# A change to a kernel

A Trainium2 kernel in raw Bass. Each change is traced through the code before it is run; then its result is given, and at the end why.

## The kernel

This version passes the check below.

~~~python
from contextlib import ExitStack
import concourse.bass as bass
from concourse import mybir
F32 = mybir.dt.float32
F32R = mybir.dt.float32r
I32 = mybir.dt.int32
ALU = mybir.AluOpType
ACT = mybir.ActivationFunctionType
AXX = mybir.AxisListType.X
P = 128
TOK = 512
LANG_BIAS = 5.0
SCALING = 2.0
DMA_INC = 16
class Count:
    def __init__(self, sem, step=1):
        self.sem, self.step, self.value = sem, step, 0
    def next(self):
        self.value += self.step
        return (self.sem, self.value)
    def mark(self):
        return (self.sem, self.value)
class Queue:
    def __init__(self):
        self.items = []
    def wait(self, *marks):
        for sem, value in marks:
            self.items.append(lambda e, sem=sem, value=value: e.wait_ge(sem, value))
    def do(self, emit, count=None):
        if count is None:
            self.items.append(emit)
            return None
        mark = count.next()
        self.items.append(lambda e: emit(e).then_inc(count.sem, count.step))
        return mark
    def replay(self, engine):
        for item in self.items:
            item(engine)
def build(nc, x, slots, langs, w0, b0, ab_table, w_gate, w_up, w_down, wb1, rhs2, ra1, b2t, b1, out):
    n_tiles, KC, _, _ = x.shape
    D = KC * P
    DFF = w_gate.shape[2]
    FCH = [min(P, DFF - j) for j in range(0, DFF, P)]
    NF = len(FCH)
    n_batch = slots.shape[0] * slots.shape[1]
    SEQ = n_tiles * TOK // n_batch
    R = 16
    GB = P // R
    GT = GB * SEQ
    NG = TOK // GT
    E = P // R
    LH = E + E * R
    TC = TOK // P
    n_lang_cols = n_tiles * TC
    at = [(nc.sbuf_base + 31) // 32 * 32]
    def region(nbytes):
        start = at[0]
        at[0] += (nbytes + 31) // 32 * 32
        return start
    def sb(name, shape, dt, offset):
        return nc.alloc_sbuf_tensor_at(name, [P] + list(shape), dt, offset=offset)
    W = 4
    GU = [4 * KC * f * W for f in FCH]
    gu_region = region(sum(GU))
    work_region = region(57344)
    act_region = region(2 * 2 * KC * TOK * W)
    raw_region = region(2 * KC * TOK * W)
    res_region = region(KC * TOK * W)
    stage_region = region(2 * TOK * W)
    const_region = at[0]
    act_hi = [sb(f"act_hi{s}", [KC, TOK], F32R, act_region + s * 2 * KC * TOK * W) for s in range(2)]
    act_lo = [sb(f"act_lo{s}", [KC, TOK], F32R, act_region + (2 * s + 1) * KC * TOK * W) for s in range(2)]
    raw = [sb(f"raw{s}", [KC, TOK], F32, raw_region + s * KC * TOK * W) for s in range(2)]
    res = [sb(f"res{m}", [TOK], F32, res_region + m * TOK * W) for m in range(KC)]
    stage = [sb(f"stage{s}", [TOK], F32, stage_region + s * TOK * W) for s in range(2)]
    gu_at = [gu_region + sum(GU[:j]) for j in range(NF)]
    gu_w = [sb(f"gate_up{j}", [4, KC, FCH[j]], F32R, gu_at[j]) for j in range(NF)]
    o = [work_region]
    def work(name, shape, dt):
        n = W
        for s in shape:
            n *= s
        h = sb(name, shape, dt, o[0])
        o[0] += (n + 31) // 32 * 32
        return h
    ab = [work(f"ab{g}", [2 * D], F32) for g in range(NG)]
    a_hi = work("a_hi", [NG, KC, P], F32R)
    a_lo = work("a_lo", [NG, KC, P], F32R)
    w0_hi = work("w0_hi", [KC, D], F32R)
    w0_lo = work("w0_lo", [KC, D], F32R)
    b_hi = [work(f"b_hi{s}", [NG, D], F32R) for s in range(2)]
    b_lo = [work(f"b_lo{s}", [NG, D], F32R) for s in range(2)]
    lh_hi = [work(f"lh_hi{s}", [TOK], F32R) for s in range(2)]
    lh_lo = [work(f"lh_lo{s}", [TOK], F32R) for s in range(2)]
    assert o[0] <= work_region + 57344
    w0_raw = sb("w0_raw", [KC, D], F32, res_region)
    c_out = [sb(f"c_out{s}", [TOK], F32, res_region + s * TOK * W) for s in range(2)]
    h_masked = sb("h_masked", [TOK], F32, res_region + 2 * TOK * W)
    o[0] = work_region
    s_buf = [work(f"s_buf{s}", [TOK], F32) for s in range(2)]
    h_hi = [work(f"h_hi{s}", [TOK], F32R) for s in range(2)]
    h_lo = [work(f"h_lo{s}", [TOK], F32R) for s in range(2)]
    down_at = o[0]
    down_hi = [work(f"down_hi{j}", [D], F32R) for j in range(NF)]
    down_lo = [work(f"down_lo{j}", [D], F32R) for j in range(NF)]
    assert o[0] <= work_region + 57344
    o[0] = gu_region
    wb1_sb = work("wb1", [KC, D + E * R], F32)
    rhs2_sb = work("rhs2", [KC, D + LH], F32)
    ra1_sb = work("ra1", [KC, LH], F32)
    b2_raw = work("b2_raw", [D], F32)
    m2_hi = work("m2_hi", [KC + 1, D], F32R)
    m2_lo = work("m2_lo", [KC + 1, D], F32R)
    ra2 = work("ra2", [KC + 1, LH], F32)
    b2_hi = work("b2_hi", [D], F32R)
    b2_lo = work("b2_lo", [D], F32R)
    GU_FREE = 7
    assert o[0] <= gu_at[GU_FREE]
    o[0] = gu_at[GU_FREE]
    lh = [work(f"lh{i}", [TC, LH], F32) for i in range(2)]
    hg = [work(f"hg{i}", [TC, E, R], F32) for i in range(2)]
    hg1t = work("hg1t", [TOK], F32)
    hg1_hi = [work(f"hg1_hi{s}", [TOK], F32R) for s in range(2)]
    hg1_lo = [work(f"hg1_lo{s}", [TOK], F32R) for s in range(2)]
    logit = work("logit", [TC, E], F32)
    top = work("top", [TC], F32)
    diff = work("diff", [TC, E], F32)
    expo = work("expo", [TC, E], F32)
    z_sum = work("z_sum", [TC], F32)
    z_inv = work("z_inv", [TC], F32)
    prob = work("prob", [TC, E], F32)
    greater = work("greater", [TC, E, E], F32)
    equal = work("equal", [TC, E, E], F32)
    rank = work("rank", [TC, E], F32)
    picked = work("picked", [TC, E], F32)
    p_sum = work("p_sum", [TC], F32)
    p_inv = work("p_inv", [TC], F32)
    gate = work("gate", [TC, E], F32)
    assert o[0] <= gu_region + sum(GU)
    o[0] = down_at
    raw.append(work("raw2", [KC, TOK], F32))
    hg2_hi = work("hg2_hi", [TOK], F32R)
    hg2_lo = work("hg2_lo", [TOK], F32R)
    o[0] = const_region
    ident = work("ident", [P], F32)
    own_batch = work("own_batch", [GT], F32)
    before = work("before", [E, E], F32)
    expert_i = work("expert_i", [E], I32)
    expert_f = work("expert_f", [E], F32)
    b0_sb = work("b0", [KC], F32)
    b1_sb = work("b1", [KC], F32)
    part_i = work("part_i", [1], I32)
    r_i = work("r_i", [1], I32)
    r_f = work("r_f", [1], F32)
    slot_i = work("slot_i", [n_batch // GB], I32)
    row_i = work("row_i", [n_batch // GB], I32)
    lang_i = work("lang_i", [n_lang_cols], I32)
    lang_f = work("lang_f", [n_lang_cols], F32)
    lang_hot = work("lang_hot", [n_lang_cols, E], F32)
    acc = [nc.alloc_psum_tensor(f"acc{m}", [P, TOK], F32) for m in range(KC)]
    ring = [nc.alloc_psum_tensor(f"ring{i}", [P, TOK], F32) for i in range(4)]
    c_dram = nc.dram_tensor("c_scratch", list(x.shape), F32, kind="Internal").ap()
    x2_dram = nc.dram_tensor("x2_scratch", list(x.shape), F32, kind="Internal").ap()
    def count(name, step=1):
        return Count(nc.alloc_semaphore(name), step)
    def dma_count(name):
        return count(name, DMA_INC)
    raw_in = [[dma_count(f"raw_in{s}_{k}") for k in range(KC)] for s in range(3)]
    res_in = [dma_count(f"res_in{m}") for m in range(KC)]
    res_out = [dma_count(f"res_out{m}") for m in range(KC)]
    w0_in = [dma_count(f"w0_in{k}") for k in range(KC)]
    stage_in = [dma_count(f"stage_in{s}") for s in range(2)]
    ab_in = [dma_count(f"ab_in{g}") for g in range(NG)]
    c_stored = [dma_count(f"c_stored{s}") for s in range(2)]
    slots_in = dma_count("slots_in")
    small_in = dma_count("small_in")
    late_in = [dma_count(f"late_in{i}") for i in range(4)]
    pe_acc = count("pe_acc")
    pe_ring = count("pe_ring")
    pe_down = count("pe_down")
    act_split = count("act_split")
    act_acc = count("act_acc")
    act_ring = count("act_ring")
    act_h = count("act_h")
    act_exp = count("act_exp")
    dve_split = count("dve_split")
    dve_acc = count("dve_acc")
    dve_ring = count("dve_ring")
    dve_h = count("dve_h")
    dve_chain = count("dve_chain")
    pool_const = count("pool_const")
    pool_w = count("pool_w")
    pe, act, dve, pool, sp = Queue(), Queue(), Queue(), Queue(), Queue()
    acc_free = [None] * KC
    ring_free = [None] * 4
    turn = [0]
    def take_ring():
        b = turn[0] % 4
        turn[0] += 1
        if ring_free[b] is not None:
            pe.wait(ring_free[b])
        return b
    def take_acc(m):
        if acc_free[m] is not None:
            pe.wait(acc_free[m])
    def mm(out_ap, lhs, rhs, start, stop, cnt=None):
        return pe.do(lambda e: e.matmul(out_ap, lhs, rhs, start=start, stop=stop, skip_group_check=True), cnt)
    def mm3(out_ap, w_hi, w_lo, v_hi, v_lo, start, stop, cnt=None):
        mm(out_ap, w_hi, v_hi, start, False)
        mm(out_ap, w_hi, v_lo, False, False)
        return mm(out_ap, w_lo, v_hi, False, stop, cnt)
    def copy(q, out_ap, in_ap, cnt=None):
        return q.do(lambda e: e.activation(out_ap, in_ap, ACT.Copy), cnt)
    def tt(q, out_ap, a, b, op, cnt=None):
        return q.do(lambda e: e.tensor_tensor(out_ap, a, b, op), cnt)
    def dma(q, dst, src, cnt):
        return q.do(lambda e: e.dma_start(dst, src), cnt)
    def plain(ap):
        return ap.bitcast(F32)
    raw_free = [[], [], []]
    unit_done = {}
    loaded, halves = {}, {}
    def raw_slot(u):
        return u % 2 if u < 2 * n_tiles else (u - 2 * n_tiles) % 3
    c_store_mark, x2_store_mark = {}, {}
    def load_unit(u, k_only=None):
        s = raw_slot(u)
        phase, t = divmod(u, n_tiles)
        src = (x, c_dram, x2_dram)[phase]
        if k_only in (None, 0):
            sp.wait(*raw_free[s])
            if phase == 1:
                sp.wait(*c_store_mark[t])
            if phase == 2:
                sp.wait(*x2_store_mark[t])
            loaded[u] = [None] * KC
        for k in (range(KC) if k_only is None else [k_only]):
            loaded[u][k] = dma(sp, raw[s][:, k, :], src[t, k], raw_in[s][k])
    def split_unit(u, ks=None):
        s, h = raw_slot(u), u % 2
        for k in (range(KC) if ks is None else ks):
            act.wait(loaded[u][k])
            if k == 0 and u >= 2:
                act.wait(unit_done[u - 2])
            hi = copy(act, act_hi[h][:, k, :], raw[s][:, k, :], act_split)
            dve.wait(hi)
            lo = tt(dve, act_lo[h][:, k, :], raw[s][:, k, :], plain(act_hi[h][:, k, :]), ALU.subtract, dve_split)
            halves.setdefault(u, [None] * KC)[k] = lo
        if u < 2 * n_tiles:
            raw_free[s] = [halves[u][KC - 1]] if halves[u][KC - 1] else []
    pool.do(lambda e: e.iota(part_i[:, :], [[0, 1]], base=0, channel_multiplier=1), pool_const)
    part_ready = pool_const.mark()
    pool.do(lambda e: e.memset(ident[:, :], 0.0), pool_const)
    pool.wait(pool_const.mark())
    ident_ready = pool.do(lambda e: e.affine_select(
        out=ident[:, :], in_=ident[:, :], compare_op=ALU.not_equal, fill=1.0, base=0,
        pattern=[[-1, P]], channel_multiplier=1), pool_const)
    slot_rows = slots.unsqueeze(1).to_broadcast([GB, R, n_batch // GB])
    dma(pool, slot_i[:, :], slot_rows, slots_in)
    dve.wait(part_ready)
    dve.do(lambda e: e.tensor_single_scalar(r_i[:, :], part_i[:, :], R - 1, ALU.bitwise_and), dve_chain)
    dve.wait(dve_chain.mark())
    dve.do(lambda e: e.tensor_copy(r_f[:, :], r_i[:, :]), dve_chain)
    dve.wait(dve_chain.mark())
    dve.wait(slots_in.mark())
    rows_ready = dve.do(lambda e: e.tensor_scalar(row_i[:, :], slot_i[:, :], float(R), r_f[:, 0:1],
                                                  ALU.mult, ALU.add), dve_chain)
    ab_free = [[] for _ in range(NG)]
    ab_ready = {}
    def gather(t):
        for g in range(NG):
            pool.wait(*ab_free[g])
            if t == 0:
                pool.wait(rows_ready)
            col = NG * t + g
            ab_ready[t, g] = pool.do(lambda e, g=g, col=col: e.indirect_dma_start(
                out=ab[g][:, :], out_offset=None, in_=ab_table,
                in_offset=bass.IndirectOffsetOnAxis(ap=row_i[:, col:col + 1], axis=0)), ab_in[g])
    a_ready, b_ready, lh_ready = {}, {}, {}
    def turn_a(t):
        s = t % 2
        for g in range(NG):
            pe.wait(ab_ready[t, g])
            if t == 0:
                pe.wait(ident_ready)
            b = take_ring()
            for k in range(KC):
                done = pe.do(lambda e, b=b, g=g, k=k: e.transpose(
                    ring[b][:, k * P:(k + 1) * P], ab[g][:, k * P:(k + 1) * P], ident[:, :]),
                    pe_ring if k == KC - 1 else None)
            act.wait(done)
            hi = copy(act, a_hi[:, g, :, :], ring[b][:, :].rearrange("p (k c) -> p k c", k=KC), act_split)
            dve.wait(hi)
            a_ready[t, g] = tt(dve, a_lo[:, g, :, :], ring[b][:, :].rearrange("p (k c) -> p k c", k=KC),
                               plain(a_hi[:, g, :, :]), ALU.subtract, dve_split)
            ring_free[b] = a_ready[t, g]
            hi = copy(act, b_hi[s][:, g, :], ab[g][:, D:2 * D], act_split)
            dve.wait(hi)
            b_ready[t, g] = tt(dve, b_lo[s][:, g, :], ab[g][:, D:2 * D], plain(b_hi[s][:, g, :]),
                               ALU.subtract, dve_split)
            ab_free[g] = [done, b_ready[t, g]]
    def lora_in(t):
        u, s = t, t % 2
        b = take_ring()
        for g in range(NG):
            pe.wait(a_ready[t, g])
            for k in range(KC):
                if g == 0:
                    pe.wait(halves[u][k])
                tok = slice(g * GT, (g + 1) * GT)
                done = mm3(ring[b][:, tok], a_hi[:, g, k, :], a_lo[:, g, k, :],
                           act_hi[u % 2][:, k, tok], act_lo[u % 2][:, k, tok], k == 0, k == KC - 1,
                           pe_ring if (g, k) == (NG - 1, KC - 1) else None)
        dve.wait(done)
        if t == 0:
            dve.wait(mask_ready)
        masked = dve.do(lambda e: e.scalar_tensor_tensor(
            out=h_masked[:, :].rearrange("p (g c) -> p g c", g=NG),
            in0=ring[b][:, :].rearrange("p (g c) -> p g c", g=NG), scalar=SCALING,
            in1=own_batch[:, :].unsqueeze(1).to_broadcast([P, NG, GT]), op0=ALU.mult, op1=ALU.mult), dve_ring)
        ring_free[b] = masked
        act.wait(masked)
        hi = copy(act, lh_hi[s][:, :], h_masked[:, :], act_split)
        dve.wait(hi)
        lh_ready[t] = tt(dve, lh_lo[s][:, :], h_masked[:, :], plain(lh_hi[s][:, :]), ALU.subtract, dve_split)
    def cond_base(t, m, k):
        mm3(acc[m][:, :], w0_hi[:, k, m * P:(m + 1) * P], w0_lo[:, k, m * P:(m + 1) * P],
            act_hi[t % 2][:, k, :], act_lo[t % 2][:, k, :], k == 0, False)
    c_slot_mark = [None, None]
    def cond_lora(t, m):
        s = t % 2
        for g in range(NG):
            tok = slice(g * GT, (g + 1) * GT)
            done = mm3(acc[m][:, tok], b_hi[s][:, g, m * P:(m + 1) * P], b_lo[s][:, g, m * P:(m + 1) * P],
                       lh_hi[s][:, tok], lh_lo[s][:, tok], False, g == NG - 1,
                       pe_acc if g == NG - 1 else None)
        o_slot = m % 2
        act.wait(done)
        if c_slot_mark[o_slot] is not None:
            act.wait(c_slot_mark[o_slot])
        acc_free[m] = act.do(lambda e: e.activation(c_out[o_slot][:, :], acc[m][:, :], ACT.Identity,
                                                    bias=b0_sb[:, m:m + 1]), act_acc)
        sp.wait(acc_free[m])
        c_slot_mark[o_slot] = dma(sp, c_dram[t, m], c_out[o_slot][:, :], c_stored[o_slot])
        c_store_mark.setdefault(t, [None, None])[o_slot] = c_slot_mark[o_slot]
        return done
    stage_free = [None, None]
    stage_turn = [0]
    gu_ready, down_ready = {}, {}
    def stage_weights(pieces):
        for kind, j in pieces:
            s = stage_turn[0] % 2
            stage_turn[0] += 1
            f = FCH[j]
            if stage_free[s] is not None:
                sp.wait(stage_free[s])
            if kind == "down":
                landed = dma(sp, stage[s][0:f, :], w_down[j * P:j * P + f, :], stage_in[s])
                view, hi, lo = stage[s][0:f, :], down_hi[j][0:f, :], down_lo[j][0:f, :]
            else:
                i = 0 if kind == "gate" else 2
                view = stage[s][:, 0:KC * f].rearrange("p (k c) -> p k c", k=KC)
                landed = dma(sp, view, (w_gate if kind == "gate" else w_up)[:, :, j * P:j * P + f], stage_in[s])
                hi, lo = gu_w[j][:, i, :, :], gu_w[j][:, i + 1, :, :]
            pool.wait(landed)
            if kind == "down" and j == 0:
                pool.wait(phase_c_done)
            first = pool.do(lambda e, hi=hi, view=view: e.tensor_copy(hi, view), pool_w)
            pool.wait(first)
            second = tt(pool, lo, view, plain(hi), ALU.subtract, pool_w)
            stage_free[s] = second
            (down_ready if kind == "down" else gu_ready)[j] = second
    gu_pieces = [(kind, j) for j in range(NF) for kind in ("gate", "up")]
    for k in range(KC):
        load_unit(0, k)
        dma(sp, w0_raw[:, k, :], w0[:, k, :], w0_in[k])
    gather(0)
    pool.do(lambda e: e.memset(own_batch[:, :], 1.0), pool_const)
    mask_view = own_batch[:, :].rearrange("p (b t) -> p b t", b=GB)
    pool.wait(pool_const.mark())
    pool.do(lambda e: e.affine_select(out=mask_view, in_=mask_view, compare_op=ALU.is_ge, fill=0.0, base=0,
                                      pattern=[[-R, GB], [0, SEQ]], channel_multiplier=1), pool_const)
    pool.wait(pool_const.mark())
    mask_ready = pool.do(lambda e: e.affine_select(
        out=mask_view, in_=mask_view, compare_op=ALU.is_ge, fill=0.0, base=R - 1,
        pattern=[[R, GB], [0, SEQ]], channel_multiplier=-1), pool_const)
    pool.do(lambda e: e.memset(before[:, :, :], 1.0), pool_const)
    pool.wait(pool_const.mark())
    before_ready = pool.do(lambda e: e.affine_select(
        out=before[:, :, :], in_=before[:, :, :], compare_op=ALU.is_gt, fill=0.0, base=0,
        pattern=[[1, E], [-1, E]], channel_multiplier=0), pool_const)
    expert_ready = pool.do(lambda e: e.iota(expert_i[:, :], [[1, E]], base=0, channel_multiplier=0), pool_const)
    for k in range(KC):
        split_unit(0, [k])
        act.wait(w0_in[k].mark())
        hi = copy(act, w0_hi[:, k, :], w0_raw[:, k, :], act_split)
        dve.wait(hi)
        w0_ready = tt(dve, w0_lo[:, k, :], w0_raw[:, k, :], plain(w0_hi[:, k, :]), ALU.subtract, dve_split)
        pe.wait(halves[0][k], w0_ready)
        if k == KC - 1:
            turn_a(0)
        for m in range(KC):
            cond_base(0, m, k)
    dma(pool, b0_sb[:, :], b0, small_in)
    dma(pool, b1_sb[:, :], b1, small_in)
    lang_rows = langs.unsqueeze(1).to_broadcast([P // SEQ, SEQ, n_lang_cols])
    dma(pool, lang_i[:, :], lang_rows, small_in)
    small_ready = small_in.mark()
    act.wait(small_ready)
    load_unit(1)
    lora_in(0)
    gather(1)
    turn_a(1)
    gather(2)
    for t in range(n_tiles):
        nxt = t + 1
        split_unit(nxt)
        if t + 2 <= n_tiles:
            load_unit(t + 2)
        for m in range(KC):
            take_acc(m)
            if t == 0:
                if m == 0:
                    pe.wait(lh_ready[0], b_ready[0, 0], b_ready[0, 1])
            else:
                for k in range(KC):
                    cond_base(t, m, k)
                if m == 0:
                    pe.wait(lh_ready[t], b_ready[t, 0], b_ready[t, 1])
            done = cond_lora(t, m)
            if m == 0 and 0 < t < n_tiles - 1:
                turn_a(nxt)
                if t + 2 < n_tiles:
                    gather(t + 2)
            if m < KC - 1:
                stage_weights(gu_pieces[3 * t + m:3 * t + m + 1])
            if m == 1 and nxt < n_tiles:
                lora_in(nxt)
        unit_done[t] = done
    phase_c_done = done
    dve.wait(small_ready, expert_ready, before_ready)
    dve.do(lambda e: e.tensor_copy(lang_f[:, :], lang_i[:, :]), dve_chain)
    dve.do(lambda e: e.tensor_copy(expert_f[:, :], expert_i[:, :]), dve_chain)
    dve.wait(dve_chain.mark())
    tt(dve, lang_hot[:, :, :], lang_f[:, :].unsqueeze(2).to_broadcast([P, n_lang_cols, E]),
       expert_f[:, :].unsqueeze(1).to_broadcast([P, n_lang_cols, E]), ALU.is_equal, dve_chain)
    U2 = 2 * n_tiles
    lh_free, hg_free = [None, None], [None, None]
    hg_ready = [{}, {}]
    hgt_ready = [{}, {}]
    s1_done = {}
    def chain(emit):
        dve.wait(dve_chain.mark())
        return dve.do(emit, dve_chain)
    def router(i, t, banks, done):
        for half in range(2):
            act.wait(done[half])
            if half == 0 and lh_free[i] is not None:
                act.wait(lh_free[i])
            got = copy(act, lh[i][:, 2 * half:2 * half + 2, :],
                       ring[banks[half]][:, 0:2 * LH].rearrange("p (c n) -> p c n", c=2), act_ring)
            ring_free[banks[half]] = got
        dve.wait(got)
        def over(ap):
            return ap[:, :].unsqueeze(2).to_broadcast([P, TC, E])
        if i == 0:
            chain(lambda e: e.scalar_tensor_tensor(
                out=logit[:, :, :], in0=lang_hot[:, TC * t:TC * t + TC, :], scalar=LANG_BIAS,
                in1=lh[i][:, :, 0:E], op0=ALU.mult, op1=ALU.add))
            logits = logit[:, :, :]
        else:
            logits = lh[i][:, :, 0:E]
        chain(lambda e: e.tensor_reduce(top[:, :], logits, AXX, ALU.max))
        d = chain(lambda e: e.tensor_tensor(diff[:, :, :], logits, over(top), ALU.subtract))
        act.wait(d)
        ex = act.do(lambda e: e.activation(expo[:, :, :], diff[:, :, :], ACT.Exp), act_exp)
        if i == 0:
            keys, weight = logits, expo[:, :, :]
        else:
            dve.wait(ex)
            chain(lambda e: e.tensor_reduce(z_sum[:, :], expo[:, :, :], AXX, ALU.add))
            chain(lambda e: e.reciprocal(z_inv[:, :], z_sum[:, :]))
            chain(lambda e: e.tensor_tensor(prob[:, :, :], expo[:, :, :], over(z_inv), ALU.mult))
            keys, weight = prob[:, :, :], prob[:, :, :]
        other = keys.unsqueeze(2).to_broadcast([P, TC, E, E])
        own = keys.unsqueeze(3).to_broadcast([P, TC, E, E])
        chain(lambda e: e.tensor_tensor(greater[:, :, :, :], other, own, ALU.is_gt))
        dve.do(lambda e: e.tensor_tensor(equal[:, :, :, :], other, own, ALU.is_equal), dve_chain)
        chain(lambda e: e.tensor_tensor(equal[:, :, :, :], equal[:, :, :, :],
                                        before[:, :, :].unsqueeze(1).to_broadcast([P, TC, E, E]), ALU.mult))
        chain(lambda e: e.tensor_tensor(greater[:, :, :, :], greater[:, :, :, :], equal[:, :, :, :], ALU.add))
        chain(lambda e: e.tensor_reduce(rank[:, :, :], greater[:, :, :, :], AXX, ALU.add))
        dve.wait(ex)
        chain(lambda e: e.scalar_tensor_tensor(out=picked[:, :, :], in0=rank[:, :, :], scalar=1.5,
                                               in1=weight, op0=ALU.is_lt, op1=ALU.mult))
        chain(lambda e: e.tensor_reduce(p_sum[:, :], picked[:, :, :], AXX, ALU.add))
        chain(lambda e: e.reciprocal(p_inv[:, :], p_sum[:, :]))
        chain(lambda e: e.scalar_tensor_tensor(out=gate[:, :, :], in0=picked[:, :, :], scalar=SCALING,
                                               in1=over(p_inv), op0=ALU.mult, op1=ALU.mult))
        if hg_free[i] is not None:
            dve.wait(hg_free[i])
        hg_ready[i][t] = chain(lambda e: e.tensor_tensor(
            hg[i][:, :, :, :], lh[i][:, :, E:LH].rearrange("p c (e r) -> p c e r", e=E),
            gate[:, :, :].unsqueeze(3).to_broadcast([P, TC, E, R]), ALU.mult))
        lh_free[i] = hg_ready[i][t]
    def route(i, t):
        u = U2 + t
        s = raw_slot(u)
        if i == 0:
            pe.wait(*loaded[u])
            if t == 0:
                pe.wait(late_ready["ra1"])
            table = ra1_sb
        else:
            pe.wait(hgt_f32_ready[t])
            table = ra2
        banks, done = [], []
        for half in range(2):
            b = take_ring()
            banks.append(b)
            for c2 in range(2):
                c = 2 * half + c2
                tok = slice(c * P, (c + 1) * P)
                cols = ring[b][:, c2 * LH:(c2 + 1) * LH]
                for k in range(KC):
                    last = k == KC - 1 and i == 0
                    ready = mm(cols, raw[s][:, k, tok], table[:, k, :], k == 0, last,
                               pe_ring if last and c2 == 1 else None)
                if i == 1:
                    ready = mm(cols, hg1t[:, tok], table[:, KC, :], False, True,
                               pe_ring if c2 == 1 else None)
            done.append(ready)
        router(i, t, banks, done)
    hgt_f32_ready = {}
    def turn_h(i, t):
        b = take_ring()
        pe.wait(hg_ready[i][t])
        flat = hg[i][:, :, :, :].rearrange("p c e r -> p c (e r)")
        for c in range(TC):
            done = pe.do(lambda e, c=c: e.transpose(ring[b][:, c * P:(c + 1) * P], flat[:, c, :], ident[:, :]),
                         pe_ring if c == TC - 1 else None)
        hg_free[i] = done
        hi_t, lo_t = (hg1_hi[t % 2], hg1_lo[t % 2]) if i == 0 else (hg2_hi, hg2_lo)
        act.wait(done)
        if i == 0:
            hgt_f32_ready[t] = copy(act, hg1t[:, :], ring[b][:, :], act_ring)
        hi = copy(act, hi_t[:, :], ring[b][:, :], act_split)
        dve.wait(hi)
        hgt_ready[i][t] = tt(dve, lo_t[:, :], ring[b][:, :], plain(hi_t[:, :]), ALU.subtract, dve_split)
        ring_free[b] = hgt_ready[i][t]
    def out_base(t, m):
        u = U2 + t
        take_acc(m)
        if m == 0:
            pe.wait(*halves[u])
            pe.wait(hgt_ready[0][t])
        cols = slice(m * P, (m + 1) * P)
        for k in range(KC):
            mm3(acc[m][:, :], m2_hi[:, k, cols], m2_lo[:, k, cols],
                act_hi[u % 2][:, k, :], act_lo[u % 2][:, k, :], k == 0, False)
        mm3(acc[m][:, :], m2_hi[:, KC, cols], m2_lo[:, KC, cols],
            hg1_hi[t % 2][:, :], hg1_lo[t % 2][:, :], False, False)
    out_stored = {}
    def out_close(t, m):
        u = U2 + t
        s = raw_slot(u)
        if m == 0:
            pe.wait(hgt_ready[1][t])
        cols = slice(m * P, (m + 1) * P)
        done = mm3(acc[m][:, :], b2_hi[:, cols], b2_lo[:, cols], hg2_hi[:, :], hg2_lo[:, :],
                   False, True, pe_acc)
        dve.wait(done)
        dve.wait(res_out[m].mark())
        acc_free[m] = dve.do(lambda e: e.scalar_tensor_tensor(
            out=res[m][:, :], in0=acc[m][:, :], scalar=b1_sb[:, m:m + 1], in1=raw[s][:, m, :],
            op0=ALU.add, op1=ALU.add), dve_acc)
        sp.wait(acc_free[m])
        dma(sp, out[t, m], res[m][:, :], res_out[m])
        if m == KC - 1:
            unit_done[u] = done
            raw_free[s] = [acc_free[m], done]
    late_ready = {}
    def load_late():
        sp.wait(gu_last[GU_FREE - 1])
        late_ready["ra1"] = dma(sp, ra1_sb[:, :, :], ra1, late_in[0])
        late_ready["wb1"] = dma(sp, wb1_sb[:, :, :], wb1, late_in[1])
        late_ready["rhs2"] = dma(sp, rhs2_sb[:, :, :], rhs2, late_in[2])
        late_ready["b2"] = dma(sp, b2_raw[:, :], b2t, late_in[3])
        pool.wait(late_ready["b2"])
        hi = pool.do(lambda e: e.tensor_copy(b2_hi[:, :], b2_raw[:, :]), pool_w)
        pool.wait(hi)
        late_ready["b2_split"] = tt(pool, b2_lo[:, :], b2_raw[:, :], plain(b2_hi[:, :]), ALU.subtract, pool_w)
    def weight_products(i):
        if i == 0:
            pe.wait(late_ready["wb1"], late_ready["rhs2"])
        ba, bb = take_ring(), take_ring()
        rows = slice(i * P, (i + 1) * P)
        for k in range(KC):
            wide = mm(ring[ba][:, :], wb1_sb[:, k, rows], rhs2_sb[:, k, 0:D], k == 0, k == KC - 1,
                      pe_ring if k == KC - 1 else None)
        for k in range(KC):
            slim = mm(ring[bb][:, 0:LH], wb1_sb[:, k, rows], rhs2_sb[:, k, D:D + LH], k == 0, k == KC - 1,
                      pe_ring if k == KC - 1 else None)
        act.wait(wide)
        hi = copy(act, m2_hi[:, i, :], ring[ba][:, :], act_split)
        dve.wait(hi)
        ring_free[ba] = tt(dve, m2_lo[:, i, :], ring[ba][:, :], plain(m2_hi[:, i, :]), ALU.subtract, dve_split)
        act.wait(slim)
        ring_free[bb] = copy(act, ra2[:, i, :], ring[bb][:, 0:LH], act_ring)
        return [ring_free[ba], ring_free[bb]]
    s_free, h_free = [None, None], [None, None]
    h_ready = {}
    gu_last = {}
    def gate_up(t, j):
        u, f, s = n_tiles + t, FCH[j], j % 2
        if t == 0:
            pe.wait(gu_ready[j])
        if j == 0:
            pe.wait(*halves[u])
        marks = []
        for i, cnt in ((0, pe_ring), (2, pe_ring)):
            b = take_ring()
            for k in range(KC):
                done = mm3(ring[b][0:f, :], gu_w[j][:, i, k, :], gu_w[j][:, i + 1, k, :],
                           act_hi[u % 2][:, k, :], act_lo[u % 2][:, k, :], k == 0, k == KC - 1,
                           cnt if k == KC - 1 else None)
            marks.append((b, done))
        (bg, gate_done), (bu, up_done) = marks
        gu_last[j] = up_done
        if j == NF - 1:
            unit_done[u] = up_done
        act.wait(gate_done)
        if s_free[s] is not None:
            act.wait(s_free[s])
        silu = act.do(lambda e: e.activation(s_buf[s][0:f, :], ring[bg][0:f, :], ACT.Silu), act_ring)
        ring_free[bg] = silu
        dve.wait(silu, up_done)
        prod = tt(dve, s_buf[s][0:f, :], s_buf[s][0:f, :], ring[bu][0:f, :], ALU.mult, dve_ring)
        ring_free[bu] = prod
        act.wait(prod)
        if h_free[s] is not None:
            act.wait(h_free[s])
        hi = copy(act, h_hi[s][0:f, :], s_buf[s][0:f, :], act_h)
        dve.wait(hi, prod)
        h_ready[j] = tt(dve, h_lo[s][0:f, :], s_buf[s][0:f, :], plain(h_hi[s][0:f, :]), ALU.subtract, dve_h)
        s_free[s] = h_ready[j]
    def down(t, j):
        f, s = FCH[j], j % 2
        pe.wait(h_ready[j])
        if t == 0:
            pe.wait(down_ready[j])
        for m in range(KC):
            if j == 0:
                take_acc(m)
            cols = slice(m * P, (m + 1) * P)
            last = j == NF - 1
            done = mm3(acc[m][:, :], down_hi[j][0:f, cols], down_lo[j][0:f, cols],
                       h_hi[s][0:f, :], h_lo[s][0:f, :], j == 0, last,
                       pe_acc if last else (pe_down if m == KC - 1 else None))
            if last:
                close_tile(t, m, done)
        h_free[s] = done
    res_loaded = {}
    def load_residual(t):
        for m in range(KC):
            if t == 0:
                sp.wait(acc_free[m])
                sp.wait(c_stored[0].mark(), c_stored[1].mark(), lh_ready[n_tiles - 1])
            sp.wait(res_out[m].mark())
            res_loaded[m] = dma(sp, res[m][:, :], x[t, m], res_in[m])
    def close_tile(t, m, done):
        dve.wait(done, res_loaded[m])
        acc_free[m] = tt(dve, res[m][:, :], acc[m][:, :], res[m][:, :], ALU.add, dve_acc)
        sp.wait(acc_free[m])
        stored = dma(sp, x2_dram[t, m], res[m][:, :], res_out[m])
        x2_store_mark.setdefault(t, []).append(stored)
    for t in range(n_tiles):
        u = n_tiles + t
        last_tile = t == n_tiles - 1
        load_unit(u + 1)
        load_residual(t)
        for j in range(NF):
            gate_up(t, j)
            if t == 0:
                stage_weights([("down", j)])
            if 2 <= j < 2 + KC:
                split_unit(u + 1, [j - 2])
            if last_tile and j == GU_FREE - 1:
                load_late()
            if last_tile and j == NF - 1:
                load_unit(U2 + 1)
            if j > 0:
                down(t, j - 1)
            if last_tile and j == NF - 1:
                route(0, 0)
        down(t, NF - 1)
    phase_f_done = pe_acc.mark()
    raw_free[2] = [phase_f_done]
    for i in range(KC + 1):
        folded = weight_products(i)
    split_unit(U2 + 1)
    load_unit(U2 + 2)
    turn_h(0, 0)
    pe.wait(*folded)
    route(1, 0)
    route(0, 1)
    pe.wait(late_ready["b2_split"])
    out_base(0, 0)
    out_base(0, 1)
    turn_h(1, 0)
    turn_h(0, 1)
    out_base(0, 2)
    route(1, 1)
    out_base(0, 3)
    for m in range(KC):
        out_close(0, m)
    route(0, 2)
    load_unit(U2 + 3)
    turn_h(1, 1)
    for t in range(1, n_tiles):
        if t + 1 < n_tiles:
            split_unit(U2 + t + 1)
        for m in range(KC):
            out_base(t, m)
            out_close(t, m)
            if m == 0 and t + 1 < n_tiles:
                turn_h(0, t + 1)
            if m == 1 and t + 1 < n_tiles:
                route(1, t + 1)
            if m == 2 and t + 2 < n_tiles:
                route(0, t + 2)
        if t + 3 < n_tiles:
            load_unit(U2 + t + 3)
        if t + 1 < n_tiles:
            turn_h(1, t + 1)
    sp.wait(*[r.mark() for r in res_out], *[c.mark() for c in c_stored])
    with nc.Block() as block:
        @block.sync
        def _(e):
            sp.replay(e)
        @block.gpsimd
        def _(e):
            pool.replay(e)
        @block.scalar
        def _(e):
            act.replay(e)
        @block.vector
        def _(e):
            dve.replay(e)
        @block.tensor
        def _(e):
            pe.replay(e)
def kernel(x, itok_B_0_23, itok_B_0_7, L0_cond_W, L0_cond_b, L0_cond_lora_As, L0_cond_lora_Bs,
           L0_ffn_W_gate, L0_ffn_W_up, L0_ffn_W_down, L1_cond_W, L1_cond_Wr, L1_cond_A, L1_cond_B,
           L1_ffn_W_base, L1_ffn_b_base, L1_ffn_W_router, L1_ffn_A, L1_ffn_B):
    import numpy as np
    import concourse.bacc as bacc
    from concourse.bass_utils import run_bass_kernel_spmd
    def chunked(w):
        w = np.asarray(w)
        return w.reshape(-1, P, w.shape[1]).transpose(1, 0, 2)
    x = np.asarray(x)
    B, S, D = x.shape
    n_tiles = B * S // TOK
    A0, B0 = np.asarray(L0_cond_lora_As), np.asarray(L0_cond_lora_Bs)
    A1, B1 = np.asarray(L1_cond_A), np.asarray(L1_cond_B)
    A2, B2 = np.asarray(L1_ffn_A), np.asarray(L1_ffn_B)
    arrays = {
        "x": x.reshape(n_tiles, TOK, D // P, P).transpose(0, 2, 3, 1),
        "slots": np.asarray(itok_B_0_23).reshape(-1, P // 16).T,
        "langs": np.asarray(itok_B_0_7).reshape(-1, P // S).T,
        "w0": chunked(np.asarray(L0_cond_W).T),
        "b0": np.asarray(L0_cond_b).reshape(-1, P).T,
        "ab_table": np.concatenate([A0.transpose(0, 2, 1), B0], axis=2).reshape(-1, 2 * D),
        "w_gate": chunked(np.asarray(L0_ffn_W_gate).T),
        "w_up": chunked(np.asarray(L0_ffn_W_up).T),
        "w_down": np.asarray(L0_ffn_W_down).T,
        "wb1": chunked(np.concatenate([np.asarray(L1_cond_W), B1.transpose(1, 0, 2).reshape(D, -1)], axis=1)),
        "rhs2": chunked(np.concatenate([np.asarray(L1_ffn_W_base).T, np.asarray(L1_ffn_W_router).T,
                                        A2.reshape(-1, D).T], axis=1)),
        "ra1": chunked(np.concatenate([np.asarray(L1_cond_Wr), A1.reshape(-1, D)], axis=0).T),
        "b2t": B2.transpose(0, 2, 1).reshape(-1, D),
        "b1": np.asarray(L1_ffn_b_base).reshape(-1, P).T,
    }
    arrays = {k: np.ascontiguousarray(v) for k, v in arrays.items()}
    nc = bacc.Bacc("TRN2", target_bir_lowering=False, num_devices=1)
    args = {k: nc.dram_tensor(f"in_{k}", v.shape, mybir.dt.from_np(v.dtype), kind="ExternalInput").ap()
            for k, v in arrays.items()}
    out = nc.dram_tensor("out", (n_tiles, D // P, P, TOK), F32, kind="ExternalOutput").ap()
    build(nc, out=out, **args)
    result = run_bass_kernel_spmd(nc, [{f"in_{k}": v for k, v in arrays.items()}], core_ids=[0])
    y = result.results[0]["out"]
    return y.transpose(0, 3, 1, 2).reshape(B, S, D)
~~~

## The check

Each version is built for the chip and then run in the instruction-level simulator with its race detector on. The run must end, and the outputs must be finite and agree with the reference within bounds. A version can fail by a data race, a semaphore race, a deadlock, NaN or inf, wrong values, a read of memory that it has not written, or a refusal by the build. The simulator fills memory that was never written with NaN and refuses most reads of bytes that still belong to an earlier tile.

## Change 1, to the kernel above

~~~diff
--- before.py
+++ after.py
@@ -111,13 +111,14 @@
     b2_raw = work("b2_raw", [D], F32)
     m2_hi = work("m2_hi", [KC + 1, D], F32R)
     m2_lo = work("m2_lo", [KC + 1, D], F32R)
-    ra2 = work("ra2", [KC + 1, LH], F32)
+    xt_hi = work("xt_hi", [KC, 2 * LH], F32R)
+    xt_lo = work("xt_lo", [KC, 2 * LH], F32R)
+    ra2 = work("ra2", [LH], F32)
     b2_hi = work("b2_hi", [D], F32R)
     b2_lo = work("b2_lo", [D], F32R)
-    GU_FREE = 7
+    GU_FREE = 8
     assert o[0] <= gu_at[GU_FREE]
-    o[0] = gu_at[GU_FREE]
-    lh = [work(f"lh{i}", [TC, LH], F32) for i in range(2)]
+    lx = [work(f"lx{s}", [TC, 2 * LH], F32) for s in range(2)]
     hg = [work(f"hg{i}", [TC, E, R], F32) for i in range(2)]
     hg1t = work("hg1t", [TOK], F32)
     hg1_hi = [work(f"hg1_hi{s}", [TOK], F32R) for s in range(2)]
@@ -139,6 +140,8 @@
     assert o[0] <= gu_region + sum(GU)
     o[0] = down_at
     raw.append(work("raw2", [KC, TOK], F32))
+    act_hi.append(work("act_hi2", [KC, TOK], F32R))
+    act_lo.append(work("act_lo2", [KC, TOK], F32R))
     hg2_hi = work("hg2_hi", [TOK], F32R)
     hg2_lo = work("hg2_lo", [TOK], F32R)
     o[0] = const_region
@@ -220,11 +223,13 @@
     raw_free = [[], [], []]
     unit_done = {}
     loaded, halves = {}, {}
-    def raw_slot(u):
+    def slot(u):
         return u % 2 if u < 2 * n_tiles else (u - 2 * n_tiles) % 3
+    def slot_before(u):
+        return u - 2 if u < 2 * n_tiles + 2 else (u - 3 if u > 2 * n_tiles + 2 else None)
     c_store_mark, x2_store_mark = {}, {}
     def load_unit(u, k_only=None):
-        s = raw_slot(u)
+        s = slot(u)
         phase, t = divmod(u, n_tiles)
         src = (x, c_dram, x2_dram)[phase]
         if k_only in (None, 0):
@@ -237,11 +242,12 @@
         for k in (range(KC) if k_only is None else [k_only]):
             loaded[u][k] = dma(sp, raw[s][:, k, :], src[t, k], raw_in[s][k])
     def split_unit(u, ks=None):
-        s, h = raw_slot(u), u % 2
+        s = h = slot(u)
         for k in (range(KC) if ks is None else ks):
             act.wait(loaded[u][k])
             if k == 0 and u >= 2:
-                act.wait(unit_done[u - 2])
+                before_u = slot_before(u)
+                act.wait(phase_f_done if before_u is None else unit_done[before_u])
             hi = copy(act, act_hi[h][:, k, :], raw[s][:, k, :], act_split)
             dve.wait(hi)
             lo = tt(dve, act_lo[h][:, k, :], raw[s][:, k, :], plain(act_hi[h][:, k, :]), ALU.subtract, dve_split)
@@ -309,7 +315,7 @@
                     pe.wait(halves[u][k])
                 tok = slice(g * GT, (g + 1) * GT)
                 done = mm3(ring[b][:, tok], a_hi[:, g, k, :], a_lo[:, g, k, :],
-                           act_hi[u % 2][:, k, tok], act_lo[u % 2][:, k, tok], k == 0, k == KC - 1,
+                           act_hi[slot(u)][:, k, tok], act_lo[slot(u)][:, k, tok], k == 0, k == KC - 1,
                            pe_ring if (g, k) == (NG - 1, KC - 1) else None)
         dve.wait(done)
         if t == 0:
@@ -445,31 +451,25 @@
     tt(dve, lang_hot[:, :, :], lang_f[:, :].unsqueeze(2).to_broadcast([P, n_lang_cols, E]),
        expert_f[:, :].unsqueeze(1).to_broadcast([P, n_lang_cols, E]), ALU.is_equal, dve_chain)
     U2 = 2 * n_tiles
-    lh_free, hg_free = [None, None], [None, None]
+    lx_ready, hg_free = {}, [None, None]
     hg_ready = [{}, {}]
     hgt_ready = [{}, {}]
-    s1_done = {}
     def chain(emit):
         dve.wait(dve_chain.mark())
         return dve.do(emit, dve_chain)
-    def router(i, t, banks, done):
-        for half in range(2):
-            act.wait(done[half])
-            if half == 0 and lh_free[i] is not None:
-                act.wait(lh_free[i])
-            got = copy(act, lh[i][:, 2 * half:2 * half + 2, :],
-                       ring[banks[half]][:, 0:2 * LH].rearrange("p (c n) -> p c n", c=2), act_ring)
-            ring_free[banks[half]] = got
-        dve.wait(got)
+    def router(i, t):
+        both = lx[t % 2]
+        mine = both[:, :, i * LH:(i + 1) * LH]
+        dve.wait(lx_ready[i, t])
         def over(ap):
             return ap[:, :].unsqueeze(2).to_broadcast([P, TC, E])
         if i == 0:
             chain(lambda e: e.scalar_tensor_tensor(
                 out=logit[:, :, :], in0=lang_hot[:, TC * t:TC * t + TC, :], scalar=LANG_BIAS,
-                in1=lh[i][:, :, 0:E], op0=ALU.mult, op1=ALU.add))
+                in1=mine[:, :, 0:E], op0=ALU.mult, op1=ALU.add))
             logits = logit[:, :, :]
         else:
-            logits = lh[i][:, :, 0:E]
+            logits = mine[:, :, 0:E]
         chain(lambda e: e.tensor_reduce(top[:, :], logits, AXX, ALU.max))
         d = chain(lambda e: e.tensor_tensor(diff[:, :, :], logits, over(top), ALU.subtract))
         act.wait(d)
@@ -500,37 +500,39 @@
         if hg_free[i] is not None:
             dve.wait(hg_free[i])
         hg_ready[i][t] = chain(lambda e: e.tensor_tensor(
-            hg[i][:, :, :, :], lh[i][:, :, E:LH].rearrange("p c (e r) -> p c e r", e=E),
+            hg[i][:, :, :, :], mine[:, :, E:LH].rearrange("p c (e r) -> p c e r", e=E),
             gate[:, :, :].unsqueeze(3).to_broadcast([P, TC, E, R]), ALU.mult))
-        lh_free[i] = hg_ready[i][t]
-    def route(i, t):
+    def route_x(t):
         u = U2 + t
-        s = raw_slot(u)
-        if i == 0:
-            pe.wait(*loaded[u])
-            if t == 0:
-                pe.wait(late_ready["ra1"])
-            table = ra1_sb
-        else:
-            pe.wait(hgt_f32_ready[t])
-            table = ra2
-        banks, done = [], []
+        v = slot(u)
+        pe.wait(*halves[u])
+        if t == 0:
+            pe.wait(late_ready["ra1_split"], *folded)
+        for c in range(TC):
+            b = take_ring()
+            tok = slice(c * P, (c + 1) * P)
+            for k in range(KC):
+                done = mm3(ring[b][:, 0:2 * LH], act_hi[v][:, k, tok], act_lo[v][:, k, tok],
+                           xt_hi[:, k, :], xt_lo[:, k, :], k == 0, k == KC - 1,
+                           pe_ring if k == KC - 1 else None)
+            act.wait(done)
+            if c == 0 and t >= 2:
+                act.wait(hg_ready[1][t - 2])
+            ring_free[b] = copy(act, lx[t % 2][:, c, :], ring[b][:, 0:2 * LH], act_ring)
+        lx_ready[0, t] = ring_free[b]
+    def route_h(t):
+        pe.wait(hgt_f32_ready[t])
         for half in range(2):
             b = take_ring()
-            banks.append(b)
             for c2 in range(2):
                 c = 2 * half + c2
-                tok = slice(c * P, (c + 1) * P)
-                cols = ring[b][:, c2 * LH:(c2 + 1) * LH]
-                for k in range(KC):
-                    last = k == KC - 1 and i == 0
-                    ready = mm(cols, raw[s][:, k, tok], table[:, k, :], k == 0, last,
-                               pe_ring if last and c2 == 1 else None)
-                if i == 1:
-                    ready = mm(cols, hg1t[:, tok], table[:, KC, :], False, True,
-                               pe_ring if c2 == 1 else None)
-            done.append(ready)
-        router(i, t, banks, done)
+                done = mm(ring[b][:, c2 * LH:(c2 + 1) * LH], hg1t[:, c * P:(c + 1) * P], ra2[:, :],
+                          True, True, pe_ring if c2 == 1 else None)
+            part = lx[t % 2][:, 2 * half:2 * half + 2, LH:2 * LH]
+            dve.wait(done)
+            ring_free[b] = tt(dve, part, part, ring[b][:, 0:2 * LH].rearrange("p (c n) -> p c n", c=2),
+                              ALU.add, dve_ring)
+        lx_ready[1, t] = ring_free[b]
     hgt_f32_ready = {}
     def turn_h(i, t):
         b = take_ring()
@@ -557,13 +559,13 @@
         cols = slice(m * P, (m + 1) * P)
         for k in range(KC):
             mm3(acc[m][:, :], m2_hi[:, k, cols], m2_lo[:, k, cols],
-                act_hi[u % 2][:, k, :], act_lo[u % 2][:, k, :], k == 0, False)
+                act_hi[slot(u)][:, k, :], act_lo[slot(u)][:, k, :], k == 0, False)
         mm3(acc[m][:, :], m2_hi[:, KC, cols], m2_lo[:, KC, cols],
             hg1_hi[t % 2][:, :], hg1_lo[t % 2][:, :], False, False)
     out_stored = {}
     def out_close(t, m):
         u = U2 + t
-        s = raw_slot(u)
+        s = slot(u)
         if m == 0:
             pe.wait(hgt_ready[1][t])
         cols = slice(m * P, (m + 1) * P)
@@ -579,13 +581,18 @@
         if m == KC - 1:
             unit_done[u] = done
             raw_free[s] = [acc_free[m], done]
-    late_ready = {}
+    late_ready, folded = {}, []
     def load_late():
         sp.wait(gu_last[GU_FREE - 1])
         late_ready["ra1"] = dma(sp, ra1_sb[:, :, :], ra1, late_in[0])
         late_ready["wb1"] = dma(sp, wb1_sb[:, :, :], wb1, late_in[1])
         late_ready["rhs2"] = dma(sp, rhs2_sb[:, :, :], rhs2, late_in[2])
         late_ready["b2"] = dma(sp, b2_raw[:, :], b2t, late_in[3])
+        pool.wait(late_ready["ra1"])
+        hi = pool.do(lambda e: e.tensor_copy(xt_hi[:, :, 0:LH], ra1_sb[:, :, :]), pool_w)
+        pool.wait(hi)
+        late_ready["ra1_split"] = tt(pool, xt_lo[:, :, 0:LH], ra1_sb[:, :, :], plain(xt_hi[:, :, 0:LH]),
+                                     ALU.subtract, pool_w)
         pool.wait(late_ready["b2"])
         hi = pool.do(lambda e: e.tensor_copy(b2_hi[:, :], b2_raw[:, :]), pool_w)
         pool.wait(hi)
@@ -606,8 +613,14 @@
         dve.wait(hi)
         ring_free[ba] = tt(dve, m2_lo[:, i, :], ring[ba][:, :], plain(m2_hi[:, i, :]), ALU.subtract, dve_split)
         act.wait(slim)
-        ring_free[bb] = copy(act, ra2[:, i, :], ring[bb][:, 0:LH], act_ring)
-        return [ring_free[ba], ring_free[bb]]
+        if i < KC:
+            hi = copy(act, xt_hi[:, i, LH:2 * LH], ring[bb][:, 0:LH], act_split)
+            dve.wait(hi)
+            ring_free[bb] = tt(dve, xt_lo[:, i, LH:2 * LH], ring[bb][:, 0:LH], plain(xt_hi[:, i, LH:2 * LH]),
+                               ALU.subtract, dve_split)
+        else:
+            ring_free[bb] = copy(act, ra2[:, :], ring[bb][:, 0:LH], act_ring)
+        folded[:] = [ring_free[ba], ring_free[bb]]
     s_free, h_free = [None, None], [None, None]
     h_ready = {}
     gu_last = {}
@@ -622,7 +635,7 @@
             b = take_ring()
             for k in range(KC):
                 done = mm3(ring[b][0:f, :], gu_w[j][:, i, k, :], gu_w[j][:, i + 1, k, :],
-                           act_hi[u % 2][:, k, :], act_lo[u % 2][:, k, :], k == 0, k == KC - 1,
+                           act_hi[slot(u)][:, k, :], act_lo[slot(u)][:, k, :], k == 0, k == KC - 1,
                            cnt if k == KC - 1 else None)
             marks.append((b, done))
         (bg, gate_done), (bu, up_done) = marks
@@ -674,61 +687,69 @@
         sp.wait(acc_free[m])
         stored = dma(sp, x2_dram[t, m], res[m][:, :], res_out[m])
         x2_store_mark.setdefault(t, []).append(stored)
+    stage_weights([("down", 0), ("down", 1)])
     for t in range(n_tiles):
         u = n_tiles + t
         last_tile = t == n_tiles - 1
         load_unit(u + 1)
         load_residual(t)
         for j in range(NF):
+            if last_tile and j == NF - 1:
+                for i in range(KC + 1):
+                    weight_products(i)
             gate_up(t, j)
-            if t == 0:
-                stage_weights([("down", j)])
+            if t == 0 and j + 2 < NF:
+                stage_weights([("down", j + 2)])
             if 2 <= j < 2 + KC:
                 split_unit(u + 1, [j - 2])
             if last_tile and j == GU_FREE - 1:
+                load_unit(U2 + 1)
                 load_late()
-            if last_tile and j == NF - 1:
-                load_unit(U2 + 1)
             if j > 0:
                 down(t, j - 1)
             if last_tile and j == NF - 1:
-                route(0, 0)
+                split_unit(U2 + 1)
+                route_x(0)
+                router(0, 0)
         down(t, NF - 1)
     phase_f_done = pe_acc.mark()
     raw_free[2] = [phase_f_done]
-    for i in range(KC + 1):
-        folded = weight_products(i)
-    split_unit(U2 + 1)
     load_unit(U2 + 2)
+    route_x(1)
     turn_h(0, 0)
-    pe.wait(*folded)
-    route(1, 0)
-    route(0, 1)
+    router(0, 1)
     pe.wait(late_ready["b2_split"])
     out_base(0, 0)
+    route_h(0)
+    router(1, 0)
+    turn_h(0, 1)
     out_base(0, 1)
+    out_base(0, 2)
     turn_h(1, 0)
-    turn_h(0, 1)
-    out_base(0, 2)
-    route(1, 1)
+    route_h(1)
+    router(1, 1)
+    split_unit(U2 + 2)
     out_base(0, 3)
     for m in range(KC):
         out_close(0, m)
-    route(0, 2)
     load_unit(U2 + 3)
+    route_x(2)
+    router(0, 2)
     turn_h(1, 1)
     for t in range(1, n_tiles):
-        if t + 1 < n_tiles:
-            split_unit(U2 + t + 1)
         for m in range(KC):
             out_base(t, m)
             out_close(t, m)
             if m == 0 and t + 1 < n_tiles:
                 turn_h(0, t + 1)
             if m == 1 and t + 1 < n_tiles:
-                route(1, t + 1)
+                route_h(t + 1)
+                router(1, t + 1)
+                if t + 2 < n_tiles:
+                    split_unit(U2 + t + 2)
             if m == 2 and t + 2 < n_tiles:
-                route(0, t + 2)
+                route_x(t + 2)
+                router(0, t + 2)
         if t + 3 < n_tiles:
             load_unit(U2 + t + 3)
         if t + 1 < n_tiles:
~~~

### Trace

1. The hunks in order.
   - Layout: `xt_hi`/`xt_lo` are added, `ra2` shrinks to `[LH]`, `GU_FREE` goes 7 to 8, the reset `o[0] = gu_at[GU_FREE]` goes, and `lx` replaces `lh`.
   - `act_hi[2]`/`act_lo[2]` are laid at `down_at`.
   - `slot` and `slot_before` replace `raw_slot` and `u % 2`; `split_unit` changes its wait.
   - `router` loses its PSUM copies. `route` splits into `route_x` (F32R, four banks) and `route_h` (two banks, DVE add).
   - `load_late` splits ra1 on Pool; `weight_products` writes `xt` or `ra2`.
   - "down" staging moves two pieces earlier. Weight products and `split_unit(U2 + 1)` move into the last tile, and the tail is reordered.

2. Shapes. `out_base(0, 3)` and transposes of `KC * P` columns into one bank give KC=4, D=512. E=8, so LH=8+128=136 and 2·LH=272. The work region holds 12288 bytes before `down_at`, then 2·NF·2048 within 57344, so NF is at most 11. The calls for `j == GU_FREE - 1` and the `late_ready` uses need NF above 8.

3. Does the late block fit below `gu_at[8]` = 65536? wb1 10240, rhs2 10368, ra1 2176, b2_raw 2048, m2 20480, xt 2·4352=8704, ra2 544, b2 halves 4096: the sum is 58656. It fits.
   From there: lx 8704 → 67360, hg 4096 → 71456, hg1t 2048 → 73504, hg1 halves 8192 → 81696, logit through gate 3104 → 84800. With NF=11 the limit is 81920 + 64·f for the last chunk, so f must be at least 45. DFF is not printed; the usual 8/3·512 = 1365 gives f=85 and 87360. This closes if DFF is of that size.

4. Overlays at `down_at`: raw2, act_hi2, act_lo2 of 8192 each and hg2 4096 total 28672, inside the 45056 of the down weights at NF=11. First writers: `load_unit(U2+2)` waits `raw_free[2] = [phase_f_done]`. `split_unit(U2+2)` has `slot_before` None, so it waits `phase_f_done`, the last `pe_acc` mark of the final down. The skill's tensor engine page says matmuls complete in program order, so every down read is over.

5. Are lx, hg and the rest written while gate/up weights are still read? lx0 sits at 58656 in gu_w[7]; lx1 runs from 63008 to 67360 and crosses into gu_w[8]; hg1 and logit reach gu_w[9] and [10]. The first writer is the ACT copy in `route_x(0)`, which follows `act.wait(done)` on a matmul queued after `gate_up(7, 10)` on PE (taking eight tiles). DVE scratch follows `dve.wait(lx_ready[0, 0])`. Closed by those waits.

6. Late DMAs write below 24832, and Pool writes xt (45312 to 54016) and b2 halves up to 58656, in gu_w[0..7]. `sp.wait(gu_last[GU_FREE - 1])` is chunk 7 of the last tile, and Pool waits for the landed DMA. `weight_products` runs before `gate_up(7, 10)` but writes only m2, xt columns LH:2LH and ra2, in gu_w[3..6], after its own PE marks.

7. Is `folded` enough for `route_x(0)`? It holds only the marks of i=4: the `dve_split` value of m2_lo[4] and the `act_ring` value of ra2. `dve_split` is raised only by DVE, and xt_lo for i=3 is an earlier increment, so the wait value covers it; xt_hi precedes it through `dve.wait(hi)`. The ra1 columns are covered by `late_ready["ra1_split"]`. ra2 for `route_h(0)` is covered by the same PE wait.

8. Slots, with U2=16. Unit 16 uses slot 0 after unit 14. Unit 17 uses slot 1 and waits `unit_done[15]`, which `gate_up(7, 10)` has set before `split_unit(U2 + 1)`. Unit 18 is step 4. Unit 19 (loop t=1, m=1) waits `unit_done[16]` from `out_close(0, 3)`; its load waits `raw_free[0]`, set there too. Unit 20 at t=2 waits `unit_done[17]`, and its load was queued at the end of t=1. Last, t=5 splits 23, after unit 20 closes at t=4. No name is missing.

9. lx reuse. `route_x(t)` for t≥2 has ACT wait `hg_ready[1][t - 2]`, the last DVE read of that slot. For t=2, `router(1, 0)` is already emitted; for t+2 in the loop, `router(1, t)` came one iteration earlier. `route_h` adds in place on DVE: the ACT copy was awaited in `router(0, t)`, always emitted earlier, and `router(1, t)` waits the second half's `dve_ring` mark, a real semaphore wait and not just queue order.

10. Single `hg1t`: `turn_h(0, t+1)` writes it after its PE transposes, and `route_h(t)` lies before those on PE: `route_h(0)` then `turn_h(0, 1)`; `route_h(1)` then `turn_h(0, 2)`; in the loop m=0 then m=1. `hg[i]` reuse: `router(0, 1)` follows `turn_h(0, 0)`, `router(1, 1)` follows `turn_h(1, 0)`, `router(1, 2)` follows `turn_h(1, 1)`, so each finds a set `hg_free`. hg2 is rewritten only after the preceding tile's closes.

11. PSUM. In `route_h` two groups with start=True share a bank. The skill's PSUM page says the second clears bits and not data; neither group accumulates afterwards, so both results stand. `route_x` uses 272 columns of one bank, with one complete group each. Each bank of `route_x` and `route_h` is read by one engine, then freed to PE by `ring_free`. The DVE add takes just one PSUM input, which that page allows.

12. Deadlock? In the last tile PE runs weight products, gate_up 10, down 9, route_x(0), down 10. ACT runs folds, silu/h, split 17, lx copies, Exp. DVE runs router(0,0) before the closing adds of down 10, and nothing in router(0,0) needs down 10. SP has `load_unit(17)` at j=7, whose raw slot was freed by the split of unit 15 and whose x2 tile 1 was stored long before. Later the four-bank rotation waits only on ACT and DVE reads already queued. No cycle appears.

13. Staging: down 0 and 1, then j+2 for j=0..8 covers 2..10. `pool.wait(phase_c_done)` still guards piece 0, and later pieces follow it on Pool. SP waiting on `stage_free` waits on Pool, which needs phase C only; its stores and loads precede on SP.

14. Values. The old router used plain fp32; now x and tables are split into hi and lo, and only lo·lo is dropped, so the error stays near fp32. The second logits are x·folded plus hg1t·ra2, as before. Only a near tie in top-2 could flip. Operands are F32R against F32R, as in the other `mm3` calls.

15. Weighing. No fault was found. The riskiest new access is lx across gu_w[7] and gu_w[8], closed by `act.wait(done)` behind the last gate_up on PE. Remaining doubts are the unprinted DFF for the space assert and a top-2 flip. The forecast is a pass.

Verdict before the run: it passes the check (chance of passing: 86 in 100).

### Result

The version passed the check.

## Why change 1 passed

A near version failed with a data race:

~~~text
RaceCondition: Single-core race (core 0)
WRITE(hg0_131) without proper synchronization with prior op READ(hg0_131) which is PE instruction #4137, but this WRITE is only synchronized with PE instructions through #4136.
Prior Instruction I-8273 :  PE Matmult wait:S[dve_chain]>=19 out=[dt.float32@ring2_set:[[512, 128], [1, 128]]] in=[dt.float32@ident_157_set:[[128, 128], [1, 128]], dt.float32@hg0_131_set:[[512, 128], [1, 128]]] start_tensor_calc=True stop_tensor_calc=True is_transpose=True tile_size=(128, 128) tile_position=(0, 0) 
[cut]
~~~

From that version to this one:

~~~diff
--- before.py
+++ after.py
@@ -521,5 +521,4 @@
             ring_free[b] = copy(act, lx[t % 2][:, c, :], ring[b][:, 0:2 * LH], act_ring)
         lx_ready[0, t] = ring_free[b]
-        router(0, t)
     def route_h(t):
         pe.wait(hgt_f32_ready[t])
@@ -535,5 +534,4 @@
                               ALU.add, dve_ring)
         lx_ready[1, t] = ring_free[b]
-        router(1, t)
     hgt_f32_ready = {}
     def turn_h(i, t):
@@ -713,4 +711,5 @@
                 split_unit(U2 + 1)
                 route_x(0)
+                router(0, 0)
         down(t, NF - 1)
     phase_f_done = pe_acc.mark()
@@ -719,7 +718,9 @@
     route_x(1)
     turn_h(0, 0)
+    router(0, 1)
     pe.wait(late_ready["b2_split"])
     out_base(0, 0)
     route_h(0)
+    router(1, 0)
     turn_h(0, 1)
     out_base(0, 1)
@@ -727,4 +728,5 @@
     turn_h(1, 0)
     route_h(1)
+    router(1, 1)
     split_unit(U2 + 2)
     out_base(0, 3)
@@ -733,4 +735,5 @@
     load_unit(U2 + 3)
     route_x(2)
+    router(0, 2)
     turn_h(1, 1)
     for t in range(1, n_tiles):
@@ -742,8 +745,10 @@
             if m == 1 and t + 1 < n_tiles:
                 route_h(t + 1)
+                router(1, t + 1)
                 if t + 2 < n_tiles:
                     split_unit(U2 + t + 2)
             if m == 2 and t + 2 < n_tiles:
                 route_x(t + 2)
+                router(0, t + 2)
         if t + 3 < n_tiles:
             load_unit(U2 + t + 3)
~~~

The place that could most easily break is the reuse of `hg[0]`. `turn_h(0, 0)` makes PE transpose `hg[0]`, and `router(0, 1)` makes DVE overwrite it. The guard is `if hg_free[i] is not None: dve.wait(hg_free[i])`, evaluated while the queues are built. It therefore protects only if `turn_h(0, 0)`, which runs `hg_free[i] = done`, is called first. In this version `turn_h(0, 0)` precedes `router(0, 1)`.

The near version called `router(0, t)` at the end of `route_x`. Then `route_x(1)` emitted the tile 1 write before `turn_h(0, 0)`, with `hg_free[0]` still None and no wait emitted. The message fits: the transpose reads `hg0_131` after `dve_chain` reaches 19. Counting gives 6 setup increments and 13 in `router(0, 0)`, so 19 is `hg_ready[0][0]`. The unnamed write is likely that of `router(0, 1)`. Its PE knowledge ends at #4136, likely the last matmul of `route_x(1)`, while the read is #4137.

The old kernel called `turn_h(0, 0)` before `route(0, 1)`, so its wait was emitted. In this version the later calls keep the order too: `turn_h(0, 1)` before `router(0, 2)`, `turn_h(1, 0)` before `router(1, 1)`. The deciding rule comes from the code; the message shows its breach.

On a chip. No chip run of this version is shown, and a pass in the simulator leaves that open.

The trace in hindsight. The forecast was right. Step 10 decided it: "so each finds a set `hg_free`" names the exact order whose absence raced in the near version. Step 15 ranked lx as the riskiest access instead; that one was closed as well, by `act.wait(done)`. The sums recount: 58656 below 65536, 84800 at the end, f at least 45 with NF=11. Step 3 rested on a guess for DFF and step 8 on eight tiles, neither printed. The pass settles that the space assert holds and that no top-2 flip pushed the checked outputs past the bounds.

To carry over. When a change moves calls that emit into queues and a wait is added only if a recorded mark exists, check for the first reuse of each buffer that the reader's call, which sets the mark, comes before the next writer's call.
